# Cross-attention with rational score weights, masked self-attention, and a routed expert MLP

A Trainium2 kernel in raw Bass, and a series of changes to it. Each change is traced through the code, then its result is given.

`build` queues instructions per engine in Python order; `mark` adds one to that engine's semaphore on completion, and `wait` holds a queue until a given count. The first part walks 104 key chunks (8 batches, `PER` = 13): `proj_steps` projects keys and values of part `i+1` into two-slot buffers while `scores` works on part `i` and `finish` and `pv` follow one and two chunks later, with score weights in `tt`, their high and low parts in `sh` and `sl`, the denominator in `dacc` on Pool and the output in `po`. Lists such as `t_free`, `sd_free`, `cx_free` and `vv_free` hold the mark of the last reader of a slot, and the next writer waits on it. The Trainium skill's page on TensorE states that matmuls complete in program order, and its PSUM page that the VectorE and ScalarE queues are strict FIFO, so a mark covers the marked work queued before it on that engine. A second part does self-attention over the queries, and a third the expert layers.

## The inputs

The reference program's inputs, by name, type and shape:

~~~text
x: float32 [8, 64, 512]
ctx_1024: float32 [8, 1601, 512]
L0_xattn_Wq: float32 [512, 512]
L0_xattn_bq: float32 [512]
L0_xattn_Wk: float32 [512, 512]
L0_xattn_bk: float32 [512]
L0_xattn_Wv: float32 [512, 512]
L0_xattn_bv: float32 [512]
L0_xattn_Wo: float32 [512, 512]
L0_xattn_bo: float32 [512]
L0_attn_Wk: float32 [512, 64]
L0_attn_Wv: float32 [512, 64]
L0_attn_Wq: float32 [8, 512, 64]
L0_attn_Wp: float32 [512, 512]
L0_attn_bp: float32 [512]
L0_ffn_rW: float32 [512, 8]
L0_ffn_rb: float32 [8]
L0_ffn_W1: float32 [8, 512, 2048]
L0_ffn_b1: float32 [8, 2048]
L0_ffn_W2: float32 [8, 2048, 512]
L0_ffn_b2: float32 [8, 512]
L0_ffn_sW1: float32 [2, 512, 2048]
L0_ffn_sb1: float32 [2, 2048]
L0_ffn_sW2: float32 [2, 2048, 512]
L0_ffn_sb2: float32 [2, 512]
~~~

## The kernel

This version passes the check below. Parts that the changes do not touch are left out, as marked.

~~~python
from contextlib import ExitStack
import concourse.bass as bass
from concourse import mybir
F32 = mybir.dt.float32
F32R = mybir.dt.float32r
BF16 = mybir.dt.bfloat16
U32 = mybir.dt.uint32
I32 = mybir.dt.int32
ALU = mybir.AluOpType
ACT = mybir.ActivationFunctionType
AX = mybir.AxisListType
P = 128
D = 512
NB = 8
NQ = 64
SKV = 1601
PARTS = [(0, 256), (256, 256), (512, 256), (768, 256), (1024, 256), (1280, 321)]
NPT = len(PARTS)
WID = 322
EPS = 1e-5
XSCALE = float(32) ** -0.5
ASCALE = float(512) ** -0.5
NE = 8
HID = 2048
class Engine:
    def __init__(self, name, sem):
        self.name, self.sem, self.n, self.ops, self.seen = name, sem, 0, [], {}
    def wait(self, *marks):
        for m in marks:
            if m is None:
                continue
            sem, value = m
            if self.seen.get(id(sem), 0) >= value:
                continue
            self.seen[id(sem)] = value
            self.ops.append(lambda e, sem=sem, value=value: e.wait_ge(sem, value))
    def do(self, fn):
        self.ops.append(fn)
    def mark(self, fn):
        self.n += 1
        sem = self.sem
        self.ops.append(lambda e: fn(e).then_inc(sem, 1))
        return (sem, self.n)
    def when(self, cond):
        self.outer = self.ops
        self.ops = []
        self.outer.append((cond, self.ops))
    def always(self):
        self.ops = self.outer
    def emit(self, e, ops=None):
        for op in self.ops if ops is None else ops:
            if isinstance(op, tuple):
                with e.If(op[0]()):
                    self.emit(e, op[1])
            else:
                op(e)
class Landing:
    def __init__(self, sem):
        self.sem, self.n = sem, 0
    def load(self, q, dst, src):
        self.n += 16
        sem = self.sem
        q.do(lambda e: e.dma_start(dst, src).then_inc(sem, 16))
        return (sem, self.n)
def build(nc, x, ctx0, ctx1, ctx2, ctx3, ctx4, ctx5, wq, bq, wk, bk, wv, bv, wo, bo, ak, av, aq, ap_, abp, rw, rb,
          w1, b1, w2, b2, out):
    ctxs = [ctx0, ctx1, ctx2, ctx3, ctx4, ctx5]
    st = ExitStack()
    with st:
        def sb(name, shape, dt=F32):
            return st.enter_context(nc.sbuf_tensor(name, shape, dt))
        def sem(name):
            return st.enter_context(nc.semaphore(name))
        PE, DVE, AC, PL, SP = (Engine(n, sem("done_" + n)) for n in ("pe", "dve", "act", "pool", "sp"))
        def landing(name):
            return Landing(sem("load_" + name))
        bank = [st.enter_context(nc.psum_tensor(f"bank{i}", [P, 512], F32)) for i in range(8)]
        sc2 = None
        NR = 9
        ident = sb("ident", [P, P])
        mask = sb("mask", [P, 64])
        iota8 = sb("iota8", [P, 8])
        iotai = sb("iotai", [P, 256], I32)
        epsb = sb("epsb", [P, 1])
        xres = sb("xres", [P, 4, D])
        xn = sb("xn", [P, 4, D])
        xT = sb("xT", [P, 4, D])
        stats = sb("stats", [P, 4, 6])
        mv = sb("mv", [P, 4, 2])
        sd = sb("sd", [P, 4])
        rstd = sb("rstd", [P, 4])
        bqt = sb("bqt", [P, 4])
        bqs = sb("bqs", [P, 4])
        bkt = sb("bkt", [P, 4])
        bvt = sb("bvt", [P, 4, 64])
# ... lines 96 to 104 left out
        b2t = sb("b2t", [10, D])
        akt = sb("akt", [P, 4, 64])
        avt = sb("avt", [P, 4, 128])
        part1 = ExitStack()
        def sb1(name, shape, dt=F32):
            return part1.enter_context(nc.sbuf_tensor(name, shape, dt))
        wkh = sb1("wkh", [P, 4, D], F32R)
        wkl = sb1("wkl", [P, 4, D], F32R)
        wvh = sb1("wvh", [P, 4, D], F32R)
        wvl = sb1("wvl", [P, 4, D], F32R)
        cxh = sb1("cxh", [P, 2, 4, WID], F32R)
        cxl = sb1("cxl", [P, 2, 4, WID], F32R)
        ctxt = sb1("ctxt", [P, 2, 4 * WID])
        kh = sb1("kh", [P, 2, 4, WID], F32R)
        kl = sb1("kl", [P, 2, 4, WID], F32R)
        vh = sb1("vh", [P, 2, 3, D], F32R)
        vl = sb1("vl", [P, 2, 3, D], F32R)
        wqt = sb1("wqt", [P, 4, D])
        wot = wqt
        qc = sb1("qc", [P, 4, D])
        qbh = sb1("qbh", [P, 2, 4, 256], F32R)
        qbl = sb1("qbl", [P, 2, 4, 256], F32R)
        tt = sb1("tt", [P, 2, 1024])
        sh = sb1("sh", [P, 2, 1024], F32R)
        sl_ = sb1("sl", [P, 2, 1024], F32R)
        sel = sb1("sel", [P, 4, P])
        wkt = tt[:, :, :].rearrange("p a (c n) -> p (a c) n", c=2)
        wvt = qc
        dacc = xn[:, :, :].rearrange("p (a c) n -> p a (c n)", a=2)
        cU = xT[:, 0, :].rearrange("p (a g q) -> p a g q", a=2, g=4)
        rden = xT[:, 1, 0:256]
        cT = xT[:, 2, :].rearrange("p (g q) -> p g q", g=4)
# ... lines 137 to 142 left out
        def load_ctx(i):
            b, s = divmod(i, NPT)
            n = PARTS[s][1]
            ctx_loaded[i] = c_ctx[i % 2].load(SP, ctxt[:, i % 2, 0:4 * n], ctxs[s][b])
        load_ctx(0)
# ... lines 148 to 195 left out
        def layernorm(src, srcs_ready, ident_ready, banks, bank_free, between=None):
# ... lines 197 to 202 left out
            AC.wait(m, m_eps)
            m = AC.mark(lambda e: e.activation(sd[:], mv[:, :, 1], ACT.Sqrt, bias=epsb[:, 0:1]))
            DVE.wait(m)
            m = DVE.mark(lambda e: e.reciprocal(rstd[:], sd[:]))
            DVE.wait(m)
            ms = []
            for t in range(4):
                ms.append(DVE.mark(lambda e, t=t: e.tensor_scalar(xn[:, t, :], src[:, t, :], mv[:, t, 0:1],
                                                                  rstd[:, t:t + 1], ALU.subtract, ALU.mult)))
            if between is not None:
                between()
            PE.wait(ident_ready)
            done = []
            for c in range(4):
# ... lines 217 to 225 left out
                E = (AC, DVE)[c % 2]
                E.wait(m)
                if E is AC:
                    done.append(E.mark(lambda e, c=c: e.copy(xT[:, c, :], banks[c][:])))
                else:
                    done.append(E.mark(lambda e, c=c: e.tensor_copy(xT[:, c, :], banks[c][:])))
            return done, ms
        def split(hi, lo, src, ready, E_lo):
            AC.wait(*ready)
            mh = AC.mark(lambda e: e.copy(hi, src))
            E_lo.wait(*ready, mh)
            ml_ = E_lo.mark(lambda e: e.tensor_tensor(lo, src, hi.bitcast(F32), ALU.subtract))
            return mh, ml_
        _, m_wks = split(wkh[:], wkl[:], wkt, [m_wk], DVE)
        cx_ready = {}
        cx_free = [None, None]
        def split_ctx(i):
            s, u = i % NPT, i % 2
            n = PARTS[s][1]
            src = ctxt[:, u, 0:4 * n].rearrange("p (c k) -> p c k", c=4)
            mh, ml_ = split(cxh[:, u, :, 0:n], cxl[:, u, :, 0:n], src,
                            [ctx_loaded[i], cx_free[u], m_pad], PL)
            cx_ready[i] = (mh, ml_)
            if i + 2 < NPT * NB:
                SP.wait(ml_)
                load_ctx(i + 2)
        pj = [bank[0], bank[1]]
        pj_free = [None, None]
        pj_n = [0]
        scb = [(bank[2], bank[3]), (bank[4], bank[5])]
        po = (bank[6], bank[7])
        kT_free = [None, None]
        vv_free = [None, None]
        k_ready, v_ready = {}, {}
        t_free = [None, None]
        sd_free = [None, None]
        dacc_m = [None]
        dacc_of = {}
        s_free = [None, None]
        def take_pj():
            i = pj_n[0] % 2
            pj_n[0] += 1
            return i
        def proj_steps(i):
            b, s = divmod(i, NPT)
            n = PARTS[s][1]
            u = i % 2
            nn_ = n + n % 2
            three = lambda h, l: ((h, 0), (h, 1), (l, 0))
            steps = []
            def kstep(g):
                def run():
                    j = take_pj()
                    PE.wait(pj_free[j], m_wks, *cx_ready[i])
                    for c in range(4):
                        for x_, (w_, lo_) in enumerate(three(wkh, wkl)):
                            mv_ = (cxh, cxl)[lo_]
                            f = lambda e, c=c, w_=w_, mv_=mv_, x_=x_: e.matmul(
                                pj[j][:, 0:nn_], w_[:, c, g * P:(g + 1) * P], mv_[:, u, c, 0:nn_],
                                start=(c == 0 and x_ == 0), stop=(c == 3 and x_ == 2))
                            m = PE.mark(f) if (c == 3 and x_ == 2) else PE.do(f)
                    AC.wait(m, kT_free[u], m_sm)
                    mh = AC.mark(lambda e: e.activation(kh[:, u, g, 0:n], pj[j][:, 0:n], ACT.Identity,
                                                        bias=bkt[:, g:g + 1]))
                    DVE.wait(mh, kT_free[u])
                    k_ready[i, g] = pj_free[j] = DVE.mark(lambda e: e.scalar_tensor_tensor(
                        kl[:, u, g, 0:n], pj[j][:, 0:n], bkt[:, g:g + 1], kh[:, u, g, 0:n].bitcast(F32),
                        ALU.add, ALU.subtract))
                return run
            def vstep(k):
                kn = min(P, n - k * P)
                def run():
                    j = take_pj()
                    PE.wait(pj_free[j], m_wvs, *cx_ready[i])
                    for c in range(4):
                        for x_, (w_, lo_) in enumerate(three(cxh, cxl)):
                            mv_ = (wvh, wvl)[lo_]
                            f = lambda e, c=c, w_=w_, mv_=mv_, x_=x_: e.matmul(
                                pj[j][0:kn, :], w_[:, u, c, k * P:k * P + kn], mv_[:, c, :],
                                start=(c == 0 and x_ == 0), stop=(c == 3 and x_ == 2))
                            m = PE.mark(f) if (c == 3 and x_ == 2) else PE.do(f)
                    if k == (n + P - 1) // P - 1:
                        cx_free[u] = m
                    AC.wait(m, vv_free[u])
                    mh = AC.mark(lambda e: e.copy(vh[0:kn, u, k, :], pj[j][0:kn, :]))
                    DVE.wait(mh, vv_free[u])
                    v_ready[i, k] = pj_free[j] = DVE.mark(lambda e: e.tensor_tensor(
                        vl[0:kn, u, k, :], pj[j][0:kn, :], vh[0:kn, u, k, :].bitcast(F32), ALU.subtract))
                return run
            return [kstep(g) for g in range(4)] + [vstep(k) for k in range((n + P - 1) // P)]
        chunks = [(b * NPT + s, k, min(P, PARTS[s][1] - k * P)) for b in range(NB) for s in range(NPT)
                  for k in range((PARTS[s][1] + P - 1) // P)]
        PER = len(chunks) // NB
        s_ready = {}
        qb_ready = {}
        qb_free = [None, None]
        def batch_queries(b):
            y = b % 2
            for h in range(4):
                r = slice(32 * h, 32 * h + 32)
                AC.wait(*q_done, m_q0, qb_free[y])
                mh = AC.mark(lambda e, h=h, r=r: e.copy(qbh[r, y, :, 64 * h:64 * h + 64],
                                                        qc[r, :, 64 * b:64 * b + 64]))
                DVE.wait(mh, qb_free[y], m_q0)
                m = DVE.mark(lambda e, h=h, r=r: e.tensor_tensor(
                    qbl[r, y, :, 64 * h:64 * h + 64], qc[r, :, 64 * b:64 * b + 64],
                    qbh[r, y, :, 64 * h:64 * h + 64].bitcast(F32), ALU.subtract))
            qb_ready[b] = (mh, m)
        def scores(n):
            i, k, kn = chunks[n]
            u, w, b = i % 2, n % 2, i // NPT
            lo, hi = scb[w]
            PE.wait(*sc_free[w], *qb_ready[b])
            for g in range(4):
                PE.wait(k_ready[i, g])
                tgt = (lo, hi)[g // 2][0:kn, 256 * (g % 2):256 * (g % 2) + 256]
                for x_, (k_, q_) in enumerate(((kh, qbh), (kh, qbl), (kl, qbh))):
                    f = lambda e, g=g, tgt=tgt, k_=k_, q_=q_, x_=x_: e.matmul(
                        tgt, k_[:, u, g, k * P:k * P + kn], q_[:, b % 2, g, :], start=(x_ == 0), stop=(x_ == 2))
                    m = PE.mark(f) if (g % 2 and x_ == 2) else PE.do(f)
                if g % 2:
                    hb = g // 2
                    r = slice(512 * hb, 512 * hb + 512)
                    pb_ = (lo, hi)[hb]
                    DVE.wait(m, t_free[w], sd_free[w])
                    mt = DVE.mark(lambda e, r=r, pb_=pb_: e.tensor_scalar(tt[0:kn, w, r], pb_[0:kn, :], -1.0, 0.0,
                                                                         ALU.mult, ALU.max))
            if n % PER == PER - 1:
                qb_free[b % 2] = m
            if k == (PARTS[i % NPT][1] + P - 1) // P - 1:
                kT_free[u] = m
            return n, mt
        def log1(n, mt):
            kn, w = chunks[n][2], n % 2
            AC.wait(mt)
            return AC.mark(lambda e: e.activation(tt[0:kn, w, :], tt[0:kn, w, :], ACT.Ln, bias=1.0))
        def recip(n, ml):
            kn, w = chunks[n][2], n % 2
            AC.wait(ml)
            return n, AC.mark(lambda e: e.activation(tt[0:kn, w, :], tt[0:kn, w, :], ACT.Exp, scale=-1.0))
        def finish(n, me):
            i, k, kn = chunks[n]
            w = n % 2
            DVE.wait(me)
            for hb in range(2):
                r = slice(512 * hb, 512 * hb + 512)
                pb_ = scb[w][hb]
                mm = DVE.mark(lambda e, r=r, pb_=pb_: e.scalar_tensor_tensor(
                    tt[0:kn, w, r], pb_[0:kn, :], 0.0, tt[0:kn, w, r], ALU.max, ALU.add))
                sc_free[w][hb] = mm
            b, y, first = i // NPT, (i // NPT) % 2, n % PER == 0
            PL.wait(mm, dacc_m[0])
            if first:
                PL.wait(dacc_free[y])
                dacc_m[0] = PL.mark(lambda e: e.tensor_copy(dacc[0:kn, y, :], tt[0:kn, w, :]))
            else:
                dacc_m[0] = PL.mark(lambda e: e.tensor_tensor(dacc[0:kn, y, :], dacc[0:kn, y, :], tt[0:kn, w, :],
                                                              ALU.add))
            sd_free[w] = dacc_m[0]
            dacc_of[b] = dacc_m[0]
        def finish2(n):
            i, k, kn = chunks[n]
            w = n % 2
            DVE.wait(s_free[w], sc_free[w][1])
            mh = DVE.mark(lambda e: e.tensor_copy(sh[0:kn, w, :], tt[0:kn, w, :]))
            DVE.wait(mh)
            t_free[w] = s_ready[n] = DVE.mark(lambda e: e.tensor_tensor(
                sl_[0:kn, w, :], tt[0:kn, w, :], sh[0:kn, w, :].bitcast(F32), ALU.subtract))
        def pv(n):
            i, k, kn = chunks[n]
            u, w = i % 2, n % 2
            first, last = n % PER == 0, n % PER == PER - 1
            PE.wait(s_ready[n], v_ready[i, k])
            if first:
                PE.wait(*po_free)
            for g in range(4):
                for x_, (v_, s_) in enumerate(((vh, sh), (vh, sl_), (vl, sh))):
                    f = lambda e, g=g, v_=v_, s_=s_, x_=x_: e.matmul(
                        po[g // 2][:, 256 * (g % 2):256 * (g % 2) + 256],
                        v_[0:kn, u, k, g * P:(g + 1) * P], s_[0:kn, w, 256 * g:256 * g + 256],
                        start=(first and g % 2 == 0 and x_ == 0), stop=(last and g % 2 == 1 and x_ == 2),
                        skip_group_check=True)
                    m = PE.mark(f) if (g == 3 and x_ == 2) else PE.do(f)
            s_free[w] = m
            if k == (PARTS[i % NPT][1] + P - 1) // P - 1:
                vv_free[u] = m
            return m
        x2_ready = [None] * 4
        def batch_out(b, m):
            y = b % 2
            md = dacc_of[b]
            for hb, E in ((0, DVE), (1, AC)):
                E.wait(m, cU_free[y])
                src = po[hb][:, :].rearrange("p (g h q) -> p g h q", g=2, h=4)
                for h in range(4):
                    r = slice(32 * h, 32 * h + 32)
                    cp = (lambda e, o, i_: e.copy(o, i_)) if E is AC else (lambda e, o, i_: e.tensor_copy(o, i_))
                    f = lambda e, cp=cp, r=r, h=h, src=src, hb=hb: cp(e, cU[r, y, 2 * hb:2 * hb + 2, :],
                                                                      src[r, :, h, :])
                    mm = E.mark(f)
                po_free[hb] = mm
            def tail():
                j = take_pj()
                PE.wait(pj_free[j], md, m_sel)
                dv = dacc[:, y, :].rearrange("p (g h q) -> p g h q", g=4, h=4)
                for h in range(4):
                    f = lambda e, h=h: e.matmul(pj[j][:, 0:256], sel[:, h, :], dv[:, :, h, :],
                                                start=(h == 0), stop=(h == 3))
                    m = PE.mark(f) if h == 3 else PE.do(f)
                dacc_free[y] = m
                DVE.wait(m, cT_free[0] if y == 0 else None)
                pj_free[j] = m = DVE.mark(lambda e: e.reciprocal(rden, pj[j][:, 0:256]))
                DVE.wait(m, *po_free_of)
                m = DVE.mark(lambda e: e.tensor_tensor(cU[:, y, :, :], cU[:, y, :, :],
                                                       rden.rearrange("p (g q) -> p g q", g=4), ALU.mult))
                DVE.wait(m, m_sm)
                m = DVE.mark(lambda e: e.tensor_tensor(cT[:, :, 64 * y:64 * y + 64], cU[:, y, :, :], bvt[:],
                                                       ALU.add))
                cU_free[y] = m
                return m
            def tail2(m):
                if b % 2:
                    t = b // 2
                    i2 = take_pj()
                    PE.wait(pj_free[i2], m, m_wo)
                    for kk in range(4):
                        f = lambda e, kk=kk: e.matmul(pj[i2][:], cT[:, kk, :], wot[:, kk, :],
                                                      start=(kk == 0), stop=(kk == 3))
                        mo = PE.mark(f) if kk == 3 else PE.do(f)
                    cT_free[0] = mo
                    DVE.wait(mo, m_xr)
                    x2_ready[t] = pj_free[i2] = DVE.mark(lambda e: e.tensor_tensor(
                        xres[:, t, :], pj[i2][:], xres[:, t, :], ALU.add))
            po_free_of = list(po_free)
            tail = (tail, tail2)
            return tail
        split_ctx(0)
        first_steps = proj_steps(0)
        m_wvs = None
        def first_keys():
            nonlocal m_wvs
            for _ in range(4):
                first_steps.pop(0)()
            _, m_wvs = split(wvh[:], wvl[:], wvt[:], [m_wv], DVE)
        ln1, _ = layernorm(xres, [m_x] * 4, m_id, bank[2:6], [None] * 4, first_keys)
# ... lines 471 to 479 left out
        for g in range(4):
# ... lines 481 to 489 left out
            q_done.append(AC.mark(lambda e, g=g, bk_=bk_: e.activation(qc[:, g, :], bk_[:], ACT.Identity,
                                                                      bias=bqs[:, g:g + 1], scale=XSCALE)))
        m_xT1 = m
        SP.wait(m)
        m_wo = c_wo.load(SP, wot[:], wo)
        for t in range(4):
            m_xr = DVE.mark(lambda e, t=t: e.tensor_tensor(xres[:, t, :], xres[:, t, :], bot[:], ALU.add))
        batch_queries(0)
        po_free = [q_done[0], q_done[1]]
        sc_free = [[q_done[2], q_done[3]], [ln1[2], ln1[3]]]
        dacc_free = [m_xT1, m_xT1]
        cU_free = [m_xT1, m_xT1]
        cT_free = [m_xT1]
        nparts = NPT * NB
        tail = mt_ = None
        late = None
        steps = []
        nchunks = len(chunks)
        for n in range(nchunks + 2):
            i, k, _ = chunks[n] if n < nchunks else (nparts - 1, 2, 0)
            nk = (PARTS[i % NPT][1] + P - 1) // P
            if n < nchunks:
                if k == 0:
                    steps = proj_steps(i + 1) if i + 1 < nparts else []
                take = (len(steps) + nk - k - 1) // (nk - k)
                now = scores(n)
                if k == 1 and i + 2 < nparts:
                    split_ctx(i + 2)
                if n % PER == 8 and i // NPT + 1 < NB:
                    batch_queries(i // NPT + 1)
            else:
                take, now = 0, None
            if n >= 2:
                m = pv(n - 2)
                if (n - 2) % PER == PER - 1:
                    tail = batch_out(chunks[n - 2][0] // NPT, m)
            if take:
                steps.pop(0)()
            if now is not None:
                ml = log1(*now)
            if late is not None:
                finish(*late)
            if take > 1:
                steps.pop(0)()
            if now is not None:
                now = recip(n, ml)
            if late is not None:
                finish2(late[0])
            for _ in range(take - 2):
                steps.pop(0)()
            if tail is not None and (n % PER == 3 or n >= nchunks):
                mt_ = tail[0]()
            if tail is not None and (n % PER == 5 or n >= nchunks):
                tail[1](mt_)
                tail = None
            late = now
        part1.close()
        NBLK = 15
        regs = {}
        p1_end = x2_ready[3]
        ln2, _ = layernorm(xres, x2_ready, m_id, bank[2:6], [sc_free[0][0], sc_free[0][1], sc_free[1][0], sc_free[1][1]])
        ring = sb("ring", [P, NR, 2048])
        ring_land = [landing(f"ring{i}") for i in range(NR)]
        ring_free = {}
        units = [("s", e, q, kind) for e in (8, 9) for q in range(4) for kind in (0, 1)]
        units += [("r", k, q, kind) for k in range(NBLK) for kind in (0, 1) for q in range(4)]
        number = {u: n for n, u in enumerate(units)}
        loaded = {}
        def load_unit(u):
            n = number[u]
            what, k, q, kind = u
            SP.wait(ring_free[units[n - NR]] if n >= NR else p1_end)
            src = (w1, w2)[kind]
            land = ring_land[n % NR]
            if what == "s":
                loaded[u] = land.load(SP, ring[:, n % NR, :], src[k, q])
            else:
                land.n += 16
                SP.do(lambda e: e.dma_start(ring[:, n % NR, :], src[regs["e", k], q]).then_inc(land.sem, 16))
                loaded[u] = (land.sem, land.n)
        part2 = ExitStack()
        def sb2(name, shape, dt=F32):
            return part2.enter_context(nc.sbuf_tensor(name, shape, dt))
# ... lines 573 to 594 left out
        AC.wait(m)
        mk2 = AC.mark(lambda e: e.copy(K2, bank[0][0:64, :]))
        Q2v = Q2.rearrange("p (b h t) -> p b h t", h=8, b=8)
        bfree = {2: ln2[0], 3: ln2[1], 4: ln2[2], 5: ln2[3], 6: po_free[0], 7: po_free[1]}
        mq2 = [None] * 8
        for h in range(8):
# ... lines 601 to 606 left out
            E = (AC, DVE)[h % 2]
            E.wait(m)
            dst = Q2v[:, :, h, :]
            src = bank[bi][0:64, :].rearrange("p (b t) -> p b t", b=8)
            if E is AC:
                mq2[h] = bfree[bi] = E.mark(lambda e, dst=dst, src=src: e.copy(dst, src))
            else:
                mq2[h] = bfree[bi] = E.mark(lambda e, dst=dst, src=src: e.tensor_copy(dst, src))
# ... lines 615 to 620 left out
        AC.wait(m)
        mv2 = AC.mark(lambda e: e.copy(V2, bank[1][:].rearrange("p (t d) -> p t d", t=4)))
        for t in range(4):
            DVE.wait(m_sm)
# ... lines 625 to 641 left out
        for bp in range(4):
# ... lines 643 to 646 left out
            m = bfree[2 + bp] = DVE.mark(lambda e, sl=sl, ps=ps: e.scalar_tensor_tensor(
                sl, ps, ASCALE, mask[:].unsqueeze(1).to_broadcast([P, 8, 64]), ALU.mult, ALU.add))
            DVE.wait(m)
            m = DVE.mark(lambda e, sl=sl, a8=a8: e.tensor_reduce(mx[:, a8], sl, AX.X, ALU.max))
            DVE.wait(m)
            m = DVE.mark(lambda e, sl=sl, a8=a8: e.tensor_tensor(
                sl, sl, mx[:, a8].unsqueeze(2).to_broadcast([P, 8, 64]), ALU.subtract))
            AC.wait(m)
            mp_.append(AC.mark(lambda e, sl=sl: e.activation(sl, sl, ACT.Exp)))
        mn_ = []
        for bp in range(4):
            sl = sm[:, 512 * bp:512 * bp + 512].rearrange("p (a s) -> p a s", s=64)
            a8 = slice(8 * bp, 8 * bp + 8)
            DVE.wait(mp_[bp])
            m = DVE.mark(lambda e, sl=sl, a8=a8: e.tensor_reduce(rs[:, a8], sl, AX.X, ALU.add))
            DVE.wait(m)
            m = DVE.mark(lambda e, a8=a8: e.reciprocal(rs[:, a8], rs[:, a8]))
# ... lines 664 to 667 left out
        for bp in range(4):
# ... lines 669 to 675 left out
            AC.wait(m)
            mpt.append(AC.mark(lambda e, bp=bp, bi=bi: e.copy(pT[:, 512 * bp:512 * bp + 512], bank[bi][:])))
            bfree[bi] = mpt[-1]
        oTv = oT.rearrange("p (h k) -> p h k", h=4)
# ... lines 680 to 682 left out
        for b in range(8):
# ... lines 684 to 688 left out
            E = (DVE, AC)[b % 2]
            E.wait(m)
            pv4 = bank[bi][:].rearrange("p (h x t) -> p h x t", h=4, x=2)
            for h2 in range(2):
                q = slice(64 * h2, 64 * h2 + 64)
                dst, src = oTv[q, :, 64 * b:64 * b + 64], pv4[q, :, h2, :]
                if E is AC:
                    m = E.mark(lambda e, dst=dst, src=src: e.copy(dst, src))
                else:
                    m = E.mark(lambda e, dst=dst, src=src: e.tensor_copy(dst, src))
# ... lines 699 to 701 left out
        for t in range(4):
            m = DVE.mark(lambda e, t=t: e.tensor_tensor(xres[:, t, :], xres[:, t, :], bpt[:], ALU.add))
        DVE.wait(m)
        for t in range(4):
# ... lines 706 to 711 left out
            DVE.wait(m)
            m = DVE.mark(lambda e, t=t, bi=bi: e.tensor_tensor(xres[:, t, :], bank[bi][:], xres[:, t, :], ALU.add))
            bfree[bi] = m
            x3_ready.append(m)
# ... lines 716 to 719 left out
        G = sb("G", [P, 2, 4, P])
        GA = xT[:, 0, :].rearrange("p (t k) -> p t k", t=4)
        GB = xT[:, 1, :].rearrange("p (t k) -> p t k", t=4)
# ... lines 723 to 746 left out
        def sb3(name, shape, dt=F32):
            return part3.enter_context(nc.sbuf_tensor(name, shape, dt))
# ... lines 749 to 756 left out
        def split_unit(n):
            if n >= 16:
                return
            u = units[n]
            x_ = n % 3
            ready = [loaded[u], p2_end] + ([ws_free[n - 3]] if n >= 3 else [])
            mh, ml_ = split(wsh[:, x_, :], wsl[:, x_, :], ring[:, n % NR, :], ready, DVE)
            ws_ready[n] = (mh, ml_)
            ring_free[u] = ml_
            if units[n + NR][0] == "s":
                load_unit(units[n + NR])
        x_split = []
        for c in range(4):
            AC.wait(ln3[c])
            mh = AC.mark(lambda e, c=c: e.copy(xTh[:, c, :], xT[:, c, :]))
            DVE.wait(mh, ln3[c])
            x_split += [mh, DVE.mark(lambda e, c=c: e.tensor_tensor(xTl[:, c, :], xT[:, c, :],
                                                                    xTh[:, c, :].bitcast(F32), ALU.subtract))]
        PE.wait(ln3[2])
        for t in range(4):
# ... lines 777 to 784 left out
        def dve(fn, *waits):
            DVE.wait(chain[0], *waits)
            chain[0] = DVE.mark(fn)
            return chain[0]
        chain = [None]
        def route1():
            b_free2 = dve(lambda e: e.tensor_tensor(gates[:], bank[2][:, 0:32].rearrange("p (t e) -> p t e", t=4),
                                                    rbt[:].unsqueeze(1).to_broadcast([P, 4, 8]), ALU.add), m_gates)
            for t in range(4):
                dve(lambda e, t=t: e.max(top[:, t, :], gates[:, t, :]))
            for t in range(4):
                dve(lambda e, t=t: e.max_index(tidx[:, t, :], top[:, t, :], gates[:, t, :]))
            m = dve(lambda e: e.tensor_tensor(pr[:, :, 0], top[:, :, 1], top[:, :, 0], ALU.subtract))
            AC.wait(m)
            me = AC.mark(lambda e: e.activation(pr[:, :, 1], pr[:, :, 0], ACT.Exp))
            dve(lambda e: e.tensor_copy(tif[:], tidx[:]))
            for n_ in range(2):
                dve(lambda e, n_=n_: e.tensor_tensor(oh[:, n_, :, :], iota8[:].unsqueeze(1).to_broadcast([P, 4, 8]),
                                                     tif[:, :, n_:n_ + 1].to_broadcast([P, 4, 8]), ALU.is_equal))
            m_sel8 = dve(lambda e: e.tensor_tensor(sel8[:], oh[:, 0, :, :], oh[:, 1, :, :], ALU.add))
            dve(lambda e: e.tensor_scalar(pr[:, :, 2], pr[:, :, 1], 1.0, None, ALU.add), me)
            dve(lambda e: e.reciprocal(pr[:, :, 2], pr[:, :, 2]))
            dve(lambda e: e.tensor_tensor(pr[:, :, 3], pr[:, :, 2], pr[:, :, 1], ALU.mult))
# ... lines 808 to 810 left out
            dve(lambda e: e.memset(wts[:], 0.5))
            m_w = dve(lambda e: e.tensor_tensor(wts[:, :, 0:8], ohw[:, 0, :, :], ohw[:, 1, :, :], ALU.add))
            PE.wait(m_sel8, b_free2, m_io)
            for t in range(4):
# ... lines 815 to 818 left out
            for t_ in range(4):
                f = lambda e, t_=t_: e.matmul(bank[2][:, 32:40], ones[:], sel8[:, t_, :], start=(t_ == 0),
                                              stop=(t_ == 3))
                m_pos = PE.mark(f) if t_ == 3 else PE.do(f)
            return m_pos, m_w
        def route2(m_pos, m_w):
            PE.wait(m_w, ln3[3])
# ... lines 826 to 828 left out
            AC.wait(m)
            m_wT = AC.mark(lambda e: e.copy(wT[:], bank[3][0:10, :]))
            dve(lambda e: e.tensor_copy(cnt[:], bank[2][:, 32:40]), m_pos)
            dve(lambda e: e.tensor_scalar(nbk[:, 0, :], cnt[:], 0.0, None, ALU.is_gt))
            for n_ in range(3):
                dve(lambda e, n_=n_: e.scalar_tensor_tensor(nbk[:, (n_ + 1) % 2, :], cnt[:], 128.0 * (n_ + 1),
                                                            nbk[:, n_ % 2, :], ALU.is_gt, ALU.add))
            src = nbk[:, 1, :]
            for n_, d in enumerate((1, 2, 4)):
# ... lines 838 to 890 left out
        def turn(k):
            y = k % 2
            PE.wait(g_marks[k][1], bank3_free[0])
            for t in range(4):
                f = lambda e, t=t: e.transpose(bank[3][:, P * t:P * t + P], GA[:, t, :], ident[:])
                m = PE.mark(f) if t == 3 else PE.do(f)
            gw_used[0] = m
            AC.wait(m, gwt_free[y])
            gwt_ready[k] = bank3_free[0] = AC.mark(lambda e: e.copy(
                GwT[:, y, :, :], bank[3][:].rearrange("p (c k) -> p c k", c=4)))
        def load_block(k):
            if k >= NE:
                SP.when(lambda k=k: regs["n", "sp"] > k)
            SP.do(lambda e: regs.__setitem__(("e", k), e.value_load(kint[0:1, k:k + 1], min_val=0, max_val=7)))
            m = b1_land[k]
            SP.do(lambda e: e.dma_start(b1r[:, k, :], b1[regs["e", k]]).then_inc(m.sem, 16))
            for kind in (0, 1):
                for q in range(4):
                    load_unit(("r", k, q, kind))
            if k >= NE:
                SP.always()
# ... lines 912 to 915 left out
        def hid(n):
# ... lines 917 to 935 left out
            mh = DVE.mark(lambda e: e.tensor_copy(hh[:, r_, :], hr[:, n % 2, :]))
            DVE.wait(mh)
            h_done[n] = DVE.mark(lambda e: e.tensor_tensor(hl[:, r_, :], hr[:, n % 2, :], hh[:, r_, :].bitcast(F32),
                                                           ALU.subtract))
# ... lines 940 to 964 left out
        LAG = 3
# ... lines 966 to 1067 left out
        for t in range(4):
            DVE.do(lambda e, t=t: e.tensor_tensor(xres[:, t, :], bank[4 + t][:], xres[:, t, :],
                                                  ALU.add).then_inc(s_fin, 1))
        c_out = landing("out")
        for t in range(4):
# ... lines 1073 to 1081 left out
def kernel(**inputs):
# ... lines 1083 to 1087 left out
    def rows(w):
        return c(w.reshape(4, P, -1).transpose(1, 0, 2))
    def spread(v):
        return c(np.broadcast_to(v.reshape(1, -1), (P, v.size)))
# ... lines 1092 to 1118 left out
    args = {k: nc.dram_tensor("in_" + k, v.shape, mybir.dt.from_np(v.dtype), kind="ExternalInput").ap()
            for k, v in arrays.items()}
    o = nc.dram_tensor("out_0", (4, P, D), F32, kind="ExternalOutput").ap()
# ... lines 1122 to 1125 left out
~~~

## The check

Each version is built for the chip and then run in the instruction-level simulator with its race detector on. The run must end, and the outputs must be finite and agree with the reference within bounds. A version can fail by a data race (a PSUM bank conflict among them), a semaphore race, a deadlock, NaN or inf, wrong values, a read of memory that it has not written, or a refusal by the build. The simulator fills memory that was never written with NaN and refuses most reads of bytes that still belong to an earlier tile.

## Change 1, to the kernel above

~~~diff
--- before.py
+++ after.py
@@ -260,7 +260,6 @@
         t_free = [None, None]
         sd_free = [None, None]
         dacc_m = [None]
-        dacc_of = {}
         s_free = [None, None]
         def take_pj():
             i = pj_n[0] % 2
@@ -271,6 +270,7 @@
             n = PARTS[s][1]
             u = i % 2
             nn_ = n + n % 2
+            c0 = b * PER + 2 * s
             three = lambda h, l: ((h, 0), (h, 1), (l, 0))
             steps = []
             def kstep(g):
@@ -354,15 +354,11 @@
                 qb_free[b % 2] = m
             if k == (PARTS[i % NPT][1] + P - 1) // P - 1:
                 kT_free[u] = m
-            return n, mt
-        def log1(n, mt):
-            kn, w = chunks[n][2], n % 2
             AC.wait(mt)
-            return AC.mark(lambda e: e.activation(tt[0:kn, w, :], tt[0:kn, w, :], ACT.Ln, bias=1.0))
-        def recip(n, ml):
-            kn, w = chunks[n][2], n % 2
+            ml = AC.mark(lambda e: e.activation(tt[0:kn, w, :], tt[0:kn, w, :], ACT.Ln, bias=1.0))
             AC.wait(ml)
-            return n, AC.mark(lambda e: e.activation(tt[0:kn, w, :], tt[0:kn, w, :], ACT.Exp, scale=-1.0))
+            me = AC.mark(lambda e: e.activation(tt[0:kn, w, :], tt[0:kn, w, :], ACT.Exp, scale=-1.0))
+            return n, me
         def finish(n, me):
             i, k, kn = chunks[n]
             w = n % 2
@@ -373,20 +369,7 @@
                 mm = DVE.mark(lambda e, r=r, pb_=pb_: e.scalar_tensor_tensor(
                     tt[0:kn, w, r], pb_[0:kn, :], 0.0, tt[0:kn, w, r], ALU.max, ALU.add))
                 sc_free[w][hb] = mm
-            b, y, first = i // NPT, (i // NPT) % 2, n % PER == 0
-            PL.wait(mm, dacc_m[0])
-            if first:
-                PL.wait(dacc_free[y])
-                dacc_m[0] = PL.mark(lambda e: e.tensor_copy(dacc[0:kn, y, :], tt[0:kn, w, :]))
-            else:
-                dacc_m[0] = PL.mark(lambda e: e.tensor_tensor(dacc[0:kn, y, :], dacc[0:kn, y, :], tt[0:kn, w, :],
-                                                              ALU.add))
-            sd_free[w] = dacc_m[0]
-            dacc_of[b] = dacc_m[0]
-        def finish2(n):
-            i, k, kn = chunks[n]
-            w = n % 2
-            DVE.wait(s_free[w], sc_free[w][1])
+            DVE.wait(mm, s_free[w])
             mh = DVE.mark(lambda e: e.tensor_copy(sh[0:kn, w, :], tt[0:kn, w, :]))
             DVE.wait(mh)
             t_free[w] = s_ready[n] = DVE.mark(lambda e: e.tensor_tensor(
@@ -407,13 +390,22 @@
                         skip_group_check=True)
                     m = PE.mark(f) if (g == 3 and x_ == 2) else PE.do(f)
             s_free[w] = m
+            y = (n // PER) % 2
+            PL.wait(s_ready[n], dacc_m[0])
+            if first:
+                PL.wait(dacc_free[y])
+                dacc_m[0] = PL.mark(lambda e: e.tensor_copy(dacc[0:kn, y, :], tt[0:kn, w, :]))
+            else:
+                dacc_m[0] = PL.mark(lambda e: e.tensor_tensor(dacc[0:kn, y, :], dacc[0:kn, y, :], tt[0:kn, w, :],
+                                                              ALU.add))
+            sd_free[w] = dacc_m[0]
             if k == (PARTS[i % NPT][1] + P - 1) // P - 1:
                 vv_free[u] = m
             return m
         x2_ready = [None] * 4
         def batch_out(b, m):
             y = b % 2
-            md = dacc_of[b]
+            md = dacc_m[0]
             for hb, E in ((0, DVE), (1, AC)):
                 E.wait(m, cU_free[y])
                 src = po[hb][:, :].rearrange("p (g h q) -> p g h q", g=2, h=4)
@@ -502,47 +494,37 @@
         cT_free = [m_xT1]
         nparts = NPT * NB
         tail = mt_ = None
-        late = None
-        steps = []
-        nchunks = len(chunks)
-        for n in range(nchunks + 2):
-            i, k, _ = chunks[n] if n < nchunks else (nparts - 1, 2, 0)
+        prev = None
+        nn = 0
+        for i in range(nparts):
+            steps = proj_steps(i + 1) if i + 1 < nparts else []
             nk = (PARTS[i % NPT][1] + P - 1) // P
-            if n < nchunks:
-                if k == 0:
-                    steps = proj_steps(i + 1) if i + 1 < nparts else []
+            for k in range(nk):
                 take = (len(steps) + nk - k - 1) // (nk - k)
-                now = scores(n)
+                now = scores(nn)
                 if k == 1 and i + 2 < nparts:
                     split_ctx(i + 2)
-                if n % PER == 8 and i // NPT + 1 < NB:
+                if nn % PER == 8 and i // NPT + 1 < NB:
                     batch_queries(i // NPT + 1)
-            else:
-                take, now = 0, None
-            if n >= 2:
-                m = pv(n - 2)
-                if (n - 2) % PER == PER - 1:
-                    tail = batch_out(chunks[n - 2][0] // NPT, m)
-            if take:
-                steps.pop(0)()
-            if now is not None:
-                ml = log1(*now)
-            if late is not None:
-                finish(*late)
-            if take > 1:
-                steps.pop(0)()
-            if now is not None:
-                now = recip(n, ml)
-            if late is not None:
-                finish2(late[0])
-            for _ in range(take - 2):
-                steps.pop(0)()
-            if tail is not None and (n % PER == 3 or n >= nchunks):
-                mt_ = tail[0]()
-            if tail is not None and (n % PER == 5 or n >= nchunks):
-                tail[1](mt_)
-                tail = None
-            late = now
+                if prev is not None:
+                    finish(*prev)
+                for _ in range(take):
+                    steps.pop(0)()
+                if tail is not None and nn % PER == 2:
+                    mt_ = tail[0]()
+                if tail is not None and nn % PER == 4:
+                    tail[1](mt_)
+                    tail = None
+                if prev is not None:
+                    m = pv(prev[0])
+                    if prev[0] % PER == PER - 1:
+                        tail = batch_out(chunks[prev[0]][0] // NPT, m)
+                prev = now
+                nn += 1
+        finish(*prev)
+        m = pv(prev[0])
+        tail = batch_out(NB - 1, m)
+        tail[1](tail[0]())
         part1.close()
         NBLK = 15
         regs = {}
~~~

The change computes Ln and Exp inside `scores`, merges `finish2` into `finish`, moves the Pool add into `dacc` to `pv`, and runs `pv` one chunk behind `scores` instead of two. Two things are to be checked: whether `vv_free[u]` holds the mark of the last `pv` reading that slot when `vstep` waits on it, and whether `scores` rewrites `tt` only after the Pool add has read it.

Value steps of part `i+1` write slot `u = (i + 1) % 2` of `vh` and `vl`, which `pv` last read for part `i-1`. In the iteration `k == 0` of part `i`, the steps run first, then `pv(prev[0])` with `prev` the last chunk of part `i-1`, and that call sets `vv_free[u]`. At `k == 0` six steps over two chunks give `take` = 7//2 = 3, seven steps give 8//2 = 4, and six steps over three chunks give 8//3 = 2, then 5//2 = 2 at `k == 1`. The four key steps come first, so every `vstep` in the loop runs at `k >= 1`, with the mark in place. Its copy and its subtract both wait on it.

`scores(nn)` rewrites `tt` at `w = nn % 2`, last used by chunk `nn-2`. Iteration `nn-1` ran `finish(nn-2)`, setting `t_free[w]`, and then `pv(nn-2)`, whose Pool operation reads `tt` and sets `sd_free[w]`. `DVE.wait(m, t_free[w], sd_free[w])` therefore holds the rewrite until that read is complete. `batch_out` directly follows `pv`, so `dacc_m[0]` there marks the batch's last add.

Verdict: it passes the check.

Result: the version passed the check.

## Change 2, to the kernel above

~~~diff
--- before.py
+++ after.py
@@ -354,15 +354,11 @@
                 qb_free[b % 2] = m
             if k == (PARTS[i % NPT][1] + P - 1) // P - 1:
                 kT_free[u] = m
-            return n, mt
-        def log1(n, mt):
-            kn, w = chunks[n][2], n % 2
             AC.wait(mt)
-            return AC.mark(lambda e: e.activation(tt[0:kn, w, :], tt[0:kn, w, :], ACT.Ln, bias=1.0))
-        def recip(n, ml):
-            kn, w = chunks[n][2], n % 2
+            ml = AC.mark(lambda e: e.activation(tt[0:kn, w, :], tt[0:kn, w, :], ACT.Ln, bias=1.0))
             AC.wait(ml)
-            return n, AC.mark(lambda e: e.activation(tt[0:kn, w, :], tt[0:kn, w, :], ACT.Exp, scale=-1.0))
+            me = AC.mark(lambda e: e.activation(tt[0:kn, w, :], tt[0:kn, w, :], ACT.Exp, scale=-1.0))
+            return n, me
         def finish(n, me):
             i, k, kn = chunks[n]
             w = n % 2
@@ -525,14 +521,10 @@
                     tail = batch_out(chunks[n - 2][0] // NPT, m)
             if take:
                 steps.pop(0)()
-            if now is not None:
-                ml = log1(*now)
             if late is not None:
                 finish(*late)
             if take > 1:
                 steps.pop(0)()
-            if now is not None:
-                now = recip(n, ml)
             if late is not None:
                 finish2(late[0])
             for _ in range(take - 2):
~~~

The change removes `log1` and `recip` and queues the Ln and Exp activations on `tt` at the end of `scores`, which now returns the Exp mark. Two things are to be checked: whether the single `mt` that Ln waits on covers both halves of `tt[0:kn, w, :]`, and whether `finish` receives through `late` the Exp mark of its own chunk.

In `scores` the loop over `g` queues a `tensor_scalar` for columns 0 to 511 at `g` = 1 and another for 512 to 1023 at `g` = 3, each through `DVE.mark`. `mt` keeps the second, whose count is higher. The DVE queue is strict FIFO and each mark adds one to the same semaphore, so reaching `mt` means that the first half has completed too. `AC.wait(mt)` stands before Ln over all 1024 columns, and `AC.wait(ml)` before Exp, which works in place on the result.

`scores(n)` returns `n, me`; the loop stores it in `now`, and `late = now` ends the iteration. In iteration n+1 `finish(*late)` receives chunk n with that chunk's Exp mark, and its `DVE.wait(me)` precedes both in-place adds. `scores(n + 1)` has by then queued `tt` work only on the other slot, `w = (n + 1) % 2`. The next rewrite of chunk n's slot is in iteration n+2, behind `t_free[w]` and `sd_free[w]`, which `finish2` and `finish` set in iteration n+1. At n = 104 `now` is None and `late` still carries chunk 103.

Verdict: it passes the check.

Result: the version passed the check.

## Change 3, on top of change 2

~~~diff
--- before.py
+++ after.py
@@ -382,7 +382,7 @@
         def finish2(n):
             i, k, kn = chunks[n]
             w = n % 2
-            DVE.wait(s_free[w], sc_free[w][1])
+            DVE.wait(s_free[w])
             mh = DVE.mark(lambda e: e.tensor_copy(sh[0:kn, w, :], tt[0:kn, w, :]))
             DVE.wait(mh)
             t_free[w] = s_ready[n] = DVE.mark(lambda e: e.tensor_tensor(
@@ -409,7 +409,7 @@
         x2_ready = [None] * 4
         def batch_out(b, m):
             y = b % 2
-            md = dacc_of[b]
+            md = dacc_m[0]
             for hb, E in ((0, DVE), (1, AC)):
                 E.wait(m, cU_free[y])
                 src = po[hb][:, :].rearrange("p (g h q) -> p g h q", g=2, h=4)
~~~

The change drops `sc_free[w][1]` from the DVE wait in `finish2` and takes `md` in `batch_out` from `dacc_m[0]` instead of `dacc_of[b]`. Two things are to be checked: whether `dacc_m[0]` is the mark of batch `b`'s last add when `batch_out` runs, and whether the copy into `sh` is ordered after the writes of `tt` in `finish` have completed.

`batch_out` for batch `b` runs in iteration n where n-2 is the batch's last chunk, directly after `pv(n - 2)`. The latest assignment of `dacc_m[0]` is by `finish(n-2)` in iteration n-1; `finish(n-1)` comes later in iteration n. So `md` is the mark of batch `b`'s last add.

At n = 1, `finish` for chunk 0 queues two DVE writes of `tt[0:kn, 0, :]`, 512 columns each. Next comes the second projection step, then `finish2(0)`. Its `DVE.wait(s_free[w])` meets None, because `pv` first runs at n = 2, and queues nothing. The only wait in between, on the step's ScalarE mark, reaches back through Exp and Ln of chunk 1 to that chunk's `mt`, which precedes both writes.

The `tensor_copy` into `sh` thus reads 1024 columns of `tt` with neither write awaited: a read racing a write on one engine. The VectorE page of the Trainium skill says the drain between operations does not make such a read safe. In the last part `steps` is empty, so no projection step stands between write and copy.

Verdict: it fails with a data race.

Result: the version failed with a data race.

~~~text
RaceCondition: Single-core race (core 0)
READ(tt) without proper synchronization with prior op WRITE(tt) which is DVE instruction #49, but this READ is only synchronized with DVE instructions through #47.
Prior Instruction I-9757 : DVE TensorScalarPtr out=[dt.float32@tt_set:[[2048, 128], [1, 512]]] in=[dt.float32@bank2_set:[[512, 128], [1, 512]], 0, dt.float32@tt_set:[[2048, 128], [1, 512]]] op0=AluOpType.max reverse0=False op1=AluOpType.add reverse1=False apply_transpose=False is_tensor_scalar_addr=False is_scalar_tensor_tensor=True is_tensor_tensor_scan=False negate_second_output=False  update:S[done_dve]++1
Current Instruction I-9761 : DVE TensorCopy out=[dt.float32r@sh_set:[[2048, 128], [1, 1024]]] in=[dt.float32@tt_set:[[2048, 128], [1, 1024]]]  update:S[done_dve]++1
~~~
